# A change to a kernel

A Trainium2 kernel in raw Bass. Each change is traced through the code before it is run; then its result is given, and at the end why.

## The inputs

From the reference program:

~~~python
kernel_name = 'mk_cond_resid_d4_seqx_r4_10edf6'
~~~

The reference program's inputs, by name, type and shape:

~~~text
x: float32 [32, 64, 512]
itok_Bx257_0_4111: int32 [32, 257]
itok_B_37_3939: int32 [32]
itok_B_0_7: int32 [32]
itok_B_0_3: int32 [32]
itok_B_0_6: int32 [32]
L0_cond_Wq: float32 [512, 512]
L0_cond_Wk: float32 [256, 512]
L0_cond_Wv: float32 [256, 512]
L0_cond_Wo: float32 [512, 512]
L0_cond_q_norm_scale: float32 [64]
L0_cond_k_norm_scale: float32 [64]
L0_cond_k_blocks: float32 [4112, 4, 16, 64]
L0_cond_v_blocks: float32 [4112, 4, 16, 64]
L1_cond_weights: float32 [8, 64, 64]
L2_cond_W_base: float32 [512, 512]
L2_cond_Wt: float32 [512, 512]
L2_cond_A: float32 [4, 16, 512]
L2_cond_B_w: float32 [4, 512, 16]
L2_cond_Wp: float32 [512, 512]
L2_cond_scaling: float32 [4]
L3_cond_W: float32 [512, 512]
L3_cond_A: float32 [8, 16, 512]
L3_cond_Bm: float32 [8, 512, 16]
L3_cond_scalings: float32 [8]
~~~

## The kernel

This version passes the check below. Parts that the changes do not touch are left out, as marked.

~~~python
import concourse.bass as bass
from concourse import mybir
from contextlib import ExitStack
import numpy as np
NB, NT, D = 32, 64, 512
G, HD = 4, 64
BLOCK, WINDOW, NSLOT = 16, 256, 257
NPOOL = 16 * NSLOT
TILES = NB // 2
C = D // 128
WS = 21
NW = 5
WK = WS * BLOCK
CH = 3
KP = WK // CH
SP_ = KP // BLOCK
NE2, NE3, RANK = 4, 8, 16
NONE = 4096
NEG = 1.0e30
_WIDTHS = [[("ident", 128), ("diff", WK), ("negc", WK), ("inv", 32), ("tpos", 1), ("e2", 1), ("e3", 1),
            ("win", 1), ("toff", NW * BLOCK), ("code", 1)],
           [("order", NW * NW * NB), ("off", 1),
            ("spread", SP_ * KP), ("ones", NB)]]
CONST, NCONST = {}, [0, 0]
# ... lines 25 to 30 left out
    def put(name, a):
        k, c, w = CONST[name]
        t[k][:a.shape[0], c:c + w] = a.reshape(a.shape[0], w)
# ... lines 34 to 53 left out
class Tile:
    def __init__(self, j, c):
        self.j, self.c = j, c
    def n(self, per, plus):
        return self.j * (2 * per) + (per * self.c + plus)
    def part(self, u):
        return 2 * self.c + u
    def b(self, u, per, plus):
        return self.j * (4 * per) + (per * self.part(u) + plus)
    def ring(self, u):
        q, r = divmod(self.part(u), 4)
        return r, self.j * 48 + 48 * (q + 1)
def after(eng, sem, value):
    if not isinstance(value, int) or value > 0:
        eng.wait_ge(sem, value)
def build(nc, xt, xtok, kvrows, wkv, wq, wo, qs, ks, w1, wb, wt, a2t, b2t, wpt, s2, w3, a3t, b3t, s3,
          table, kvl, subj, ad2, ad3, const, constf, out):
    f32, i32, f16 = mybir.dt.float32, mybir.dt.int32, mybir.dt.float16
    ALU, ACT, AX = mybir.AluOpType, mybir.ActivationFunctionType, mybir.AxisListType.X
    ctx = ExitStack()
    with ctx:
        def sb(name, shape, dt=f32):
            return ctx.enter_context(nc.sbuf_tensor(name, shape, dt))
        def sem(name):
            return ctx.enter_context(nc.semaphore(name))
        newkv = nc.dram_tensor("newkv", [NB * NT + 1, 2 * G * HD], f32).ap()
        newkv_t = newkv[1:NB * NT + 1, :].rearrange("(n p) f -> n p f", p=128)
        cst = [sb("cst", [128, NCONST[0]]), sb("cst_few", [NB, NCONST[1]])]
        def con(name, rows=128):
            k, c, w = CONST[name]
            return cst[k][0:rows, c:c + w]
        ident = con("ident")
        wkv_s = sb("wkv_s", [128, C, 512])
        wq_s = sb("wq_s", [128, C, 512])
        wo_s = sb("wo_s", [128, C, 512])
        wb_s = sb("wb_s", [128, C, 512])
        w3_s = sb("w3_s", [128, C, 512])
        wide = sb("wide", [128, 2, C, 512])
        wt_s, wpt_s = wide[:, 0], wide[:, 1]
        flat = wide[:].rearrange("p a c n -> p (a c n)")
# ... lines 94 to 96 left out
        kv_s = [windows[0:KP, CH * 512 * i:CH * 512 * (i + 1)].rearrange("p (c n) -> p c n", c=CH) for i in range(4)]
        same = windows[0:NB, 0:NW * WS * NB // 2].bitcast(f16).rearrange("p (j n) -> p j n", j=NW)
        rows = windows[0:BLOCK, NW * WS * NB:(NW + 2) * WS * NB].rearrange("p (k n) -> p k n", k=2)
        a2_s = sb("a2_s", [128, C, 64])
        b2_s = sb("b2_s", [128, C, 64])
        a3_s = sb("a3_s", [128, C, 128])
        b3_s = sb("b3_s", [128, 512])
        down2 = sb("down2", [128, C, 64])
        up2 = sb("up2", [128, 512])
        scl2, scl3 = sb("scl2", [128, 1]), sb("scl3", [128, 1])
        idx2, idx3 = sb("idx2", [128, NB], i32), sb("idx3", [128, NB], i32)
# ... lines 108 to 112 left out
        limit = sb("limit", [128, NB])
        start = sb("start", [128, NB])
        pos = sb("pos", [128, TILES])
        ang = sb("ang", [128, TILES, 32])
        turns = sb("turns", [128, TILES, 32])
        rest = sb("rest", [128, TILES, 32])
        sinx = sb("sinx", [128, TILES, 32])
        nsinx = sb("nsinx", [128, TILES, 32])
        cosx = sb("cosx", [128, TILES, 32])
        nscale = {"q": sb("qscale", [128, 64]), "k": sb("kscale", [128, 64])}
        costab = {"q": sb("qcos", [128, TILES, 64]), "k": sb("kcos", [128, TILES, 64])}
        sintab = {"q": sb("qsin", [128, TILES, 64]), "k": sb("ksin", [128, TILES, 64])}
        kvc = sb("kvc", [NB, 2], i32)
        kvcf = sb("kvcf", [NB, 3])
        first_slot = sb("first_slot", [NB, 1], i32)
        blk_i = sb("blk_i", [NB, WS], i32)
        blk = sb("blk", [NB, WS])
        blkd = sb("blkd", [NB, WS, NB])
        blkrow = sb("blkrow", [NB, WS, NB])
        later = sb("later", [NB, NW, NW * NB], f16)
        wt_tok = sb("wt_tok", [NB, NW * BLOCK])
        wt_ge = sb("wt_ge", [NB, NW * BLOCK])
        cover = sb("cover", [NB, NW * BLOCK], f16)
        code = sb("code", [NB, NW * BLOCK])
        wcode = sb("wcode", [NB, NW * BLOCK], f16)
        none = sb("none", [BLOCK, WS * NB])
        down_t = sb("down_t", [64, 512])
        idx_all = sb("idx_all", [KP, NB, 2 * CH], i32)
        idx_b = [sb(f"idx_b{i}", [KP, 2 * CH], i32) for i in range(2)]
        xt_s = [sb(f"xt_s{i}", [128, C, 128]) for i in range(4)]
        kvo = [sb(f"kvo{i}", [128, 512]) for i in range(2)]
        nr = {}
        for w, h in (("q", 8), ("k", 4)):
            nr[w] = dict(sq=sb(w + "_sq", [128, h, 64]), ss=sb(w + "_ss", [128, h]), ms=sb(w + "_ms", [128, h]),
                         rstd=sb(w + "_rstd", [128, h]), n=sb(w + "_n", [128, h, 64]), t1=sb(w + "_t1", [128, h, 64]),
                         t2=sb(w + "_t2", [128, h, 64]))
        half = sb("half", [128, 8])
        kt_s = sb("kt_s", [128, 2, WK])
        qrot = sb("qrot", [128, 512])
        qz = sb("qz", [128, 2, 512])
        mask = [sb(f"mask{i}", [128, WK]) for i in range(2)]
        negmax = sb("negmax", [128, G])
        psum_p = [sb(f"psum_p{i}", [128, G]) for i in range(2)]
        rinv = [sb(f"rinv{i}", [128, G]) for i in range(2)]
        pt_s = [sb(f"pt_s{i}", [KP, CH, 128]) for i in range(G)]
        ot_s = sb("ot_s", [128, 4, 128])
        xtok_s = sb("xtok_s", [128, 512])
        x1 = sb("x1", [128, 512])
        w1raw = sb("w1raw", [128, 128])
        w1i = sb("w1i", [128, 128])
        x2t = sb("x2t", [128, C, 128])
        x3t = sb("x3t", [128, C, 128])
        z2m = sb("z2m", [128, 128])
        z3m = sb("z3m", [128, 128])
        xo = sb("xo", [128, 512])
        subj_s = sb("subj_s", [1, 2], i32)
        gb = [ctx.enter_context(nc.psum_tensor(f"gb{i}", [128, 512], f32)) for i in range(2)]
        sbk = [ctx.enter_context(nc.psum_tensor(f"sbk{i}", [128, 512], f32)) for i in range(2)]
        tb = [ctx.enter_context(nc.psum_tensor(f"tb{i}", [128, 512], f32)) for i in range(2)]
        ob = [ctx.enter_context(nc.psum_tensor(f"ob{i}", [128, 512], f32)) for i in range(2)]
        names = """row0_stored l_const l_few l_table l_kvc l_kv l_scale l_wq l_wo l_wb l_w3 l_low3 l_up l_ad
            set_dve blk_ready zeroed tab_ready sin_done slot_ready scale_ready qtab_ready
            blkd_ready blkrow_mm blkrow_ev covered later_ready lose_mm  wcode_ready win_mm rows_ready
            idx_mm idx_ready down_mm down_ev downt_mm downt_ev up_mm up_ev w_ident
            ka_mm k_sq k_copied k_ss k_ms k_rstd k_t2 k_n k_rot
            q_mm q_sq q_ss q_ms q_rstd q_n q_t2 q_rot qt_mm qz_ready l_xq
            kt_mm kt_ev s_mm mask_band mask_start mask_ready negs_ready exp_done rinv_ready prob_ready
            pt_mm pt_ev pv_mm ot_ev idx_copied
            wo_mm x1_ready l_xtok l_subj l_w1 w1i_ready l1_mm x2_ready z2_mm z2_ready x3_mm x3_ready
            z3_mm z3_ready out_mm xo_ready stored""".split()
        S = {n: sem(n) for n in names}
        l_wkv = [sem(f"l_wkv{i}") for i in range(C)]
        l_xt = [sem(f"l_xt{i}") for i in range(4)]
        kv_stored = [sem(f"kv_stored{i}") for i in range(2)]
        kv_old = [sem(f"kv_old{i}") for i in range(4)]
        kv_new = [sem(f"kv_new{i}") for i in range(4)]
        block = ctx.enter_context(nc.Block())
        def wait_alone(eng, *waits):
            waits = [(sem, v if isinstance(v, int) else eng.snap(eng.to_reg(v)))
                     for sem, v in waits if not isinstance(v, int) or v > 0]
            if waits:
                eng.wait_ge(S["l_const"], 16)
                for sem, v in waits:
                    eng.wait_ge(sem, v)
        HALF_A = TILES // 2
        def tables(eng, w):
            lo, hi = (nscale[w][:, 32 * a:32 * a + 32].unsqueeze(1).to_broadcast([128, TILES, 32]) for a in (0, 1))
            return [eng.tensor_tensor(costab[w][:, :, 0:32], cosx[:], lo, ALU.mult),
                    eng.tensor_tensor(costab[w][:, :, 32:64], cosx[:], hi, ALU.mult),
                    eng.tensor_tensor(sintab[w][:, :, 32:64], sinx[:], lo, ALU.mult),
                    eng.tensor_tensor(sintab[w][:, :, 0:32], nsinx[:], hi, ALU.mult)]
        @block.sync
        def _(sp):
            def load_xt(n, i):
                sp.dma_start(xt_s[i][:], xt[n]).then_inc(l_xt[i], 16)
            load_xt(0, 0)
            for c in range(C):
                sp.dma_start(wkv_s[:, c], wkv[:, c]).then_inc(l_wkv[c], 16)
            for i in range(1, 4):
                load_xt(i, i)
            for w, src in (("q", qs), ("k", ks)):
                sp.dma_start(nscale[w][:], src.partition_broadcast(128)).then_inc(S["l_scale"], 16)
            def store_kv(n, i):
                sp.wait_ge(S["k_rot"], n + 1)
                sp.dma_start(newkv_t[n], kvo[i][:]).then_inc(kv_stored[i], 16)
            pieces = [(w[:, c], src[:, c], name) for w, src, name in
                      ((wq_s, wq, "l_wq"), (wb_s, wb, "l_wb"), (w3_s, w3, "l_w3"), (wt_s, wt, "l_up"), (wpt_s, wpt, "l_up"),
                       (wo_s, wo, "l_wo")) for c in range(C)]
            pieces += [(a2_s[:], a2t, "l_up"), (b2_s[:], b2t, "l_up"), (a3_s[:], a3t, "l_low3"), (b3_s[:], b3t, "l_low3")]
            each = -(-len(pieces) // (TILES - 4))
            for n in range(TILES):
                if n < TILES - 4:
                    sp.wait_ge(S["ka_mm"], n + 1)
                    load_xt(n + 4, n % 4)
                store_kv(n, n % 2)
                if n == 0:
                    sp.dma_start(ot_s[:], xt[0]).then_inc(S["l_xq"], 16)
                for dst, src, name in pieces[n * each:(n + 1) * each]:
                    sp.dma_start(dst, src).then_inc(S[name], 16)
            def load_xq(n, before):
                after(sp, S["q_mm"], before)
                sp.dma_start(xt_s[0][:], xt[n]).then_inc(S["l_xq"], 16)
            def tile(t, first, last):
                if not last:
                    load_xq(t.n(1, 1), t.n(1, 1))
                after(sp, S["x1_ready"], t.n(1, 0))
                sp.dma_start(xtok_s[:], xtok[t.n(1, 0)]).then_inc(S["l_xtok"], 16)
                sp.dma_start(subj_s[:], subj[t.n(1, 0)]).then_inc(S["l_subj"], 16)
                after(sp, S["w1i_ready"], t.n(1, 0))
                wait_alone(sp, (S["l_subj"], t.n(16, 16)))
                for u in range(2):
                    s = sp.value_load(subj_s[0:1, u:u + 1], min_val=0, max_val=7)
                    sp.dma_start(w1raw[64 * u:64 * u + 64, 64 * u:64 * u + 64], w1[s]).then_inc(S["l_w1"], 16)
                if not first:
                    sp.wait_ge(S["xo_ready"], t.n(1, 0))
                    sp.dma_start(out[t.n(1, -1)], xo[:]).then_inc(S["stored"], 16)
            sp.wait_ge(S["ka_mm"], TILES)
            sp.wait_ge(S["zeroed"], 1)
            tile(Tile(0, 0), True, False)
            with sp.Fori(0, TILES // 2 - 1) as j:
                for c in (1, 2):
                    tile(Tile(j, c), False, False)
            tile(Tile(TILES // 2 - 1, 1), False, True)
            sp.wait_ge(S["xo_ready"], TILES)
            sp.dma_start(out[TILES - 1], xo[:]).then_inc(S["stored"], 16)
            sp.wait_ge(S["stored"], 16 * (TILES + 1))
        @block.gpsimd
        def _(pool):
            nc.gpsimd.dma_start(kvc[:, 0:1], kvl.rearrange("(b a) -> b a", a=1)).then_inc(S["l_kvc"], 16)
            nc.gpsimd.memset(half[:], -0.5)
            nc.gpsimd.memset(qz[:], 0.0)
            nc.gpsimd.memset(up2[:], 0.0)
            nc.gpsimd.memset(z2m[:], 0.0)
            nc.gpsimd.memset(w1raw[:], 0.0).then_inc(S["zeroed"], 1)
            pool.wait_ge(S["zeroed"], 1)
            nc.gpsimd.dma_start(newkv[0:1, :], up2[127:128, :]).then_inc(S["row0_stored"], 16)
            def root(w, h, value):
                pool.wait_ge(S[w + "_ms"], value)
                nc.gpsimd.tensor_tensor(nr[w]["rstd"][:], nr[w]["ms"][:], half[:, 0:h], ALU.pow).then_inc(S[w + "_rstd"], 1)
            P = nc.gpsimd
            pool.wait_ge(S["slot_ready"], 1)
# ... lines 274 to 281 left out
            for n in range(4):
                root("k", 4, n + 1)
            pool.wait_ge(S["scale_ready"], 1)
            pool.wait_ge(S["sin_done"], 1)
            tables(P, "q")[-1].then_inc(S["qtab_ready"], 1)
            for n in range(4, HALF_A):
                root("k", 4, n + 1)
            for name, w in (("l_wb", wb_s), ("l_w3", w3_s)):
                pool.wait_ge(S[name], 16 * C)
                for c in range(C):
                    d = w[:, c, 128 * c:128 * c + 128]
                    last = nc.gpsimd.tensor_tensor(d, d, ident, ALU.add)
            last.then_inc(S["w_ident"], 1)
            root("q", 8, 1)
            def copy_index(t, u, k):
                i = (t.part(u) + k) % 2
                n = t.b(u, 1, k)
                src = idx_all[:, n:n + 1, :] if isinstance(n, int) else idx_all[:, bass.ds(n, 1), :]
                nc.gpsimd.tensor_copy(idx_b[i][:], src.rearrange("p a k -> p (a k)")).then_inc(S["idx_copied"], 1)
            def gather(t, u, k, new):
                r, done = t.ring(u + k)
                i = (t.part(u) + k) % 2
                for c in range(CH):
                    nc.gpsimd.indirect_dma_start(
                        kv_s[r][:, c, :], None, newkv if new else kvrows,
                        bass.IndirectOffsetOnAxis(ap=idx_b[i][:, new * CH + c:new * CH + c + 1], axis=0),
                        bounds_check=NB * NT if new else NPOOL * BLOCK - 1, oob_is_err=False,
                    ).then_inc((kv_new if new else kv_old)[r], 16)
            t0 = Tile(0, 0)
            def gather_first(k):
                copy_index(t0, 0, k)
                pool.wait_ge(S["idx_copied"], k + 1)
                gather(t0, 0, k, 0)
            pool.wait_ge(S["idx_ready"], 1)
            gather_first(0)
            with pool.Fori(HALF_A, TILES) as i:
                root("k", 4, i + 1)
            def lay_over(t, u, k):
                r, done = t.ring(u + k)
                wait_alone(pool, (kv_old[r], done))
                gather(t, u, k, 1)
            def norm(t, u, k):
# ... lines 324 to 331 left out
                nc.gpsimd.tensor_tensor(w1i[:], w1raw[:], ident, ALU.add).then_inc(S["w1i_ready"], 1)
# ... lines 333 to 369 left out
        def _(act):
# ... lines 371 to 380 left out
            def key_tile(n, i, free):
                act.wait_ge(S["ka_mm"], n + 1)
                after(act, S["k_ss"], n)
                nc.scalar.activation(nr["k"]["sq"][:], gb[i][:, 0:256].rearrange("p (g d) -> p g d", g=G),
                                     ACT.Square).then_inc(S["k_sq"], 1)
                after(act, kv_stored[i], free)
                nc.scalar.activation(kvo[i][:], gb[i][:], ACT.Copy).then_inc(S["k_copied"], 1)
            def square(n, bank):
                act.wait_ge(S["q_mm"], n)
                nc.scalar.activation(nr["q"]["sq"][:], bank[:].rearrange("p (h d) -> p h d", h=8),
                                     ACT.Square).then_inc(S["q_sq"], 1)
            def queries(n, used, bank):
                act.wait_ge(S["qt_mm"], n)
                after(act, S["s_mm"], used)
                for h in range(2):
                    nc.scalar.activation(qz[64 * h:64 * h + 64, h], bank[64 * h:64 * h + 64, :],
                                         ACT.Copy).then_inc(S["qz_ready"], 1)
            for n in range(4):
                key_tile(n, n % 2, 16 * (n // 2))
            HW = WS * NB // 2
            def evac(dst, src, ready, done):
                act.wait_ge(S[ready], 1)
                nc.scalar.activation(dst, src, ACT.Copy).then_inc(S[done], 1)
# ... lines 404 to 407 left out
                key_tile(n, n % 2, 16 * (n // 2))
            square(1, sbk[0])
            evac(idx_all[:], tb[0][0:KP, 0:2 * CH * NB].rearrange("p (k b) -> p b k", b=NB), "idx_mm", "idx_ready")
            with act.Fori(HALF_A // 2, TILES // 2) as j:
                for i in range(2):
                    key_tile(j * 2 + i, i, j * 16)
            act.wait_ge(S["zeroed"], 1)
            queries(1, 0, sbk[1])
            evac(down_t[:], tb[1][0:64, :], "down_mm", "down_ev")
            evac(up2[0:64, :], ob[0][0:64, :], "up_mm", "up_ev")
            evac(down2[:], ob[1][:, 0:C * 64].rearrange("p (c r) -> p c r", c=C), "downt_mm", "downt_ev")
            def exps(t, u, k, g):
                i = (t.part(u) + k) % 2
                act.wait_ge(S["negs_ready"], t.b(u, 4, 4 * k + g + 1))
                after(act, S["pt_mm"], t.b(u, 4, 4 * (k - 2) + g + 1))
                nc.scalar.activation(prob[i][:, g, :], neg_s[:, g, :], ACT.Exp, bias=negmax[:, g:g + 1], scale=-1.0,
                                     accum_out=psum_p[i][:, g:g + 1]).then_inc(S["exp_done"], 1)
# ... lines 425 to 429 left out
            def attn_out(t, u):
                act.wait_ge(S["pv_mm"], t.b(u, 2, 2))
                after(act, S["wo_mm"], t.n(1, 0))
                nc.scalar.activation(ot_s[:, :, 64 * u:64 * u + 64],
                                     ob[u][:, 0:256].rearrange("p (k t) -> p k t", k=4), ACT.Copy).then_inc(S["ot_ev"], 1)
            def evac(src, dst, ready, value, done):
                act.wait_ge(S[ready], value)
                nc.scalar.activation(dst, src, ACT.Copy).then_inc(S[done], 1)
            def layer1(t):
                evac(gb[1][:].rearrange("p (c t) -> p c t", c=C), x2t[:], "l1_mm", t.n(1, 0), "x2_ready")
            def layer2(t):
                evac(gb[1][:].rearrange("p (c t) -> p c t", c=C), x3t[:], "x3_mm", t.n(1, 0), "x3_ready")
            def layer3(t):
                act.wait_ge(S["out_mm"], t.n(1, 0))
                act.wait_ge(S["stored"], t.n(16, 0))
                nc.scalar.activation(xo[:], gb[0][:], ACT.Copy).then_inc(S["xo_ready"], 1)
            def tile(t, first, last):
                exps(t, 0, 1, 0)
                probs_t(t, 0, 0)
                exps(t, 0, 1, 1)
                probs_t(t, 0, 1)
                exps(t, 0, 1, 2)
                exps(t, 0, 1, 3)
                if not last:
                    square(t.n(1, 2), gb[0])
                if not first:
                    layer1(t)
                probs_t(t, 0, 2)
                probs_t(t, 0, 3)
                if not first:
                    layer2(t)
                attn_out(t, 0)
                if not last:
                    queries(t.n(1, 2), t.b(1, 4, 4), gb[1])
                if not first:
                    layer3(t)
                probs_t(t, 1, 0)
                probs_t(t, 1, 1)
                if not last:
                    exps(t, 1, 1, 0)
                    exps(t, 1, 1, 1)
                probs_t(t, 1, 2)
                probs_t(t, 1, 3)
                if not last:
                    exps(t, 1, 1, 2)
                attn_out(t, 1)
                if not last:
                    exps(t, 1, 1, 3)
# ... lines 478 to 490 left out
        def _(dve):
# ... lines 492 to 496 left out
            V = nc.vector
# ... lines 498 to 519 left out
            MAGIC = 1.5 * 2.0 ** 23
# ... lines 521 to 538 left out
                def done(step):
                    return S[w + "_" + step]
# ... lines 541 to 562 left out
            def key_tile(n, i):
                k = kvo[i][:, 0:256].rearrange("p (g d) -> p g d", g=G)
                norm_rotate("k", 4, k, k, n, n + 1)
# ... lines 566 to 582 left out
            HW = WS * NB // 2
# ... lines 584 to 596 left out
            def query_tile(t, plus, between, bank):
                norm_rotate("q", 8, bank[:].rearrange("p (h d) -> p h d", h=8), qrot[:].rearrange("p (h d) -> p h d", h=8),
                            t.n(1, plus), t.n(1, plus + 1), between=between,
                            gate=lambda: after(dve, S["qt_mm"], t.n(1, plus)))
# ... lines 601 to 606 left out
            def make_mask(t, u, k):
                m = mask[(t.part(u) + k) % 2]
                n = t.b(u, 1, k)
                col = (lambda a: a[:, n:n + 1]) if isinstance(n, int) else (lambda a: a[:, bass.ds(n, 1)])
                V.scalar_tensor_tensor(m[:], con("diff"), col(band), con("diff"), ALU.subtract, ALU.mult).then_inc(S["mask_band"], 1)
                dve.wait_ge(S["mask_band"], t.b(u, 1, k + 1))
                V.scalar_tensor_tensor(m[:], con("negc"), col(start), m[:], ALU.add, ALU.max).then_inc(S["mask_start"], 1)
                dve.wait_ge(S["mask_start"], t.b(u, 1, k + 1))
                V.tensor_scalar(m[:], m[:], col(limit), -NEG, ALU.is_gt, ALU.mult).then_inc(S["mask_ready"], 1)
            def keys_t(t, u, k):
                for p in range(2):
                    dve.wait_ge(S["kt_mm"], t.b(u, 2, 2 * k + p + 1))
                    after(dve, S["s_mm"], t.b(u, 4, 4 * k - 2 + 2 * p))
                    V.tensor_copy(kt_s[:, p, :], tb[p][:, 0:WK]).then_inc(S["kt_ev"], 1)
            def scores(t, u, k):
                dve.wait_ge(S["mask_ready"], t.b(u, 1, k + 1))
                for g in range(G):
                    wait_alone(dve, (S["s_mm"], t.b(u, 4, 4 * k + g + 1)),
                               (S["exp_done"], t.b(u, 4, 4 * (k - 1) + g + 1)))
                    V.tensor_tensor_reduce(out=neg_s[:, g, :], in0=sbk[g % 2][:, 0:WK], in1=mask[(t.part(u) + k) % 2][:],
                                           scale=-1.0 / 16, scalar=3.0e38, op0=ALU.add, op1=ALU.min,
                                           accum_out=negmax[:, g:g + 1]).then_inc(S["negs_ready"], 1)
            def inverse(t, u, k):
                i = (t.part(u) + k) % 2
                for p in range(2):
                    dve.wait_ge(S["exp_done"], t.b(u, 4, 4 * k + 2 * p + 2))
                    V.reciprocal(rinv[i][:, 2 * p:2 * p + 2], psum_p[i][:, 2 * p:2 * p + 2]).then_inc(S["rinv_ready"], 1)
            def attn_residual(t):
                dve.wait_ge(S["wo_mm"], t.n(1, 0))
                dve.wait_ge(S["l_xtok"], t.n(16, 0))
                V.tensor_tensor(x1[:], gb[0][:], xtok_s[:], ALU.add).then_inc(S["x1_ready"], 1)
            def pick(t, z, ready, picks, rows_, bank, done):
                dve.wait_ge(S[ready], t.n(1, 0))
                n = t.n(2, -2)
                p = picks[0:rows_, n:n + 2] if isinstance(n, int) else picks[0:rows_, bass.ds(n, 2)]
                V.tensor_tensor(z[0:rows_, :].rearrange("p (u t) -> p u t", u=2),
                                ob[bank][0:rows_, 0:128].rearrange("p (u t) -> p u t", u=2),
                                p.unsqueeze(2).to_broadcast([rows_, 2, 64]), ALU.mult).then_inc(S[done], 1)
            def tile(t, first, last):
                keys_t(t, 0, 1)
                make_mask(t, 0, 1)
                if not first:
                    attn_residual(t)
                scores(t, 0, 1)
                inverse(t, 0, 1)
                def between():
                    if not first:
                        pick(t, z2m, "z2_mm", pick2, 64, 1, "z2_ready")
                    if not last:
                        make_mask(t, 1, 1)
                if last:
                    between()
                else:
                    query_tile(t, 1, between, gb[0])
                    keys_t(t, 1, 1)
                if not first:
                    pick(t, z3m, "z3_mm", pick3, 128, 1, "z3_ready")
                if not last:
                    scores(t, 1, 1)
                    inverse(t, 1, 1)
            t0 = Tile(0, 0)
            make_mask(t0, 0, 0)
            keys_t(t0, 0, 0)
            scores(t0, 0, 0)
# ... lines 671 to 675 left out
            tile(Tile(TILES // 2 - 1, 1), False, True)
            end = Tile(TILES // 2, 0)
            attn_residual(end)
            pick(end, z2m, "z2_mm", pick2, 64, 1, "z2_ready")
            pick(end, z3m, "z3_mm", pick3, 128, 1, "z3_ready")
        @block.tensor
        def _(pe):
            mm = nc.tensor.matmul
            def dense(bank, lhs, rhs, more=None):
                for c in range(C):
                    last = mm(bank, lhs(c), rhs(c), start=(c == 0), stop=(c == C - 1 and more is None))
                return last
            def key_tile(r, rounds, free):
                i = r % 2
                pe.wait_ge(l_xt[r], rounds)
                after(pe, S["k_copied"], free)
                dense(gb[i][:], lambda c: xt_s[r][:, c, :], lambda c: wkv_s[:, c, :]).then_inc(S["ka_mm"], 1)
            def queries(loads, bank, xt_sb):
                pe.wait_ge(S["l_xq"], loads)
                dense(bank[:], lambda c: xt_sb[:, c, :], lambda c: wq_s[:, c, :]).then_inc(S["q_mm"], 1)
# ... lines 696 to 708 left out
            HW = WS * NB // 2
# ... lines 710 to 752 left out
            def keys_t(t, u, k):
                r, done = t.ring(u + k)
                pe.wait_ge(kv_new[r], done)
                for p in range(2):
                    after(pe, S["pt_ev"], t.b(u, 4, 4 * (k - 2) + 3 + p))
                    for c in range(CH):
                        last = nc.tensor.transpose(tb[p][:, KP * c:KP * c + KP], kv_s[r][:, c, 128 * p:128 * p + 128],
                                                   ident[0:KP, 0:KP])
                    last.then_inc(S["kt_mm"], 1)
            def scores(t, u, k, heads):
                if (t.part(u) + k) % 2 == 0 and heads[0] == 0:
                    pe.wait_ge(S["qz_ready"], t.n(2, 2 * ((u + k) // 2) + 2))
                for g in heads:
                    p, h = g // 2, g % 2
                    pe.wait_ge(S["kt_ev"], t.b(u, 2, 2 * k + p + 1))
                    after(pe, S["negs_ready"], t.b(u, 4, 4 * k + g - 1))
                    v = (u + k) % 2
                    mm(sbk[g % 2][:, 0:WK], qz[:, h, 256 * p + 128 * v:256 * p + 128 * v + 128], kt_s[:, p, :],
                       start=True, stop=True).then_inc(S["s_mm"], 1)
# ... lines 772 to 793 left out
            def project(t):
                pe.wait_ge(S["ot_ev"], t.b(0, 1, 0))
                dense(gb[0][:], lambda c: ot_s[:, c, :], lambda c: wo_s[:, c, :]).then_inc(S["wo_mm"], 1)
            def layer1(t, queries_in_bank):
                pe.wait_ge(S["x1_ready"], t.n(1, 0))
                pe.wait_ge(S["w1i_ready"], t.n(1, 0))
                if queries_in_bank:
                    pe.wait_ge(S["qz_ready"], t.n(2, 2))
                for c in range(C):
                    last = mm(gb[1][:, 128 * c:128 * c + 128], x1[:, 128 * c:128 * c + 128], w1i[:], start=True, stop=True)
                last.then_inc(S["l1_mm"], 1)
            def ranks2(t):
                pe.wait_ge(S["x2_ready"], t.n(1, 0))
                dense(ob[1][0:64, 0:128], lambda c: down2[:, c, :], lambda c: x2t[:, c, :]).then_inc(S["z2_mm"], 1)
            def layer2(t):
                for k in range(C):
                    o = gb[1][:, 128 * k:128 * k + 128]
                    dense(o, lambda c: wb_s[:, c, 128 * k:128 * k + 128], lambda c: x2t[:, c, :], more=True)
                    if k == 0:
                        pe.wait_ge(S["z2_ready"], t.n(1, 0))
                    last = mm(o, up2[:, 128 * k:128 * k + 128], z2m[:], start=False, stop=True)
                last.then_inc(S["x3_mm"], 1)
            def ranks3(t):
                pe.wait_ge(S["x3_ready"], t.n(1, 0))
                dense(ob[1][:, 0:128], lambda c: a3_s[:, c, :], lambda c: x3t[:, c, :]).then_inc(S["z3_mm"], 1)
            def layer3(t, queries_in_bank):
                if queries_in_bank:
                    pe.wait_ge(S["q_t2"], t.n(1, 2))
                dense(gb[0][:], lambda c: x3t[:, c, :], lambda c: w3_s[:, c, :], more=True)
                pe.wait_ge(S["z3_ready"], t.n(1, 0))
                mm(gb[0][:], z3m[:], b3_s[:], start=False, stop=True).then_inc(S["out_mm"], 1)
            def tile(t, first, last):
                keys_t(t, 0, 1)
                if not first:
                    project(t)
                scores(t, 0, 1, (0, 1))
                probs_t(t, 0, 0, False)
                probs_t(t, 0, 1, False)
                scores(t, 0, 1, (2, 3))
                if not last:
                    if not first:
                        pe.wait_ge(S["x1_ready"], t.n(1, 0))
                    else:
                        pe.wait_ge(S["k_copied"], TILES)
                    queries(t.n(16, 32), gb[0], xt_s[0])
                if not first:
                    layer1(t, True)
                values(t, 0, 0)
                probs_t(t, 0, 2, False)
                probs_t(t, 0, 3, False)
                if not first:
                    ranks2(t)
                    layer2(t)
                values(t, 0, 1)
                if not last:
                    keys_t(t, 1, 1)
                if not first:
                    ranks3(t)
                if not last:
                    queries_t(t.n(1, 2), gb[1])
                if not first:
                    layer3(t, not last)
                probs_t(t, 1, 0, last)
                probs_t(t, 1, 1, last)
                if not last:
                    scores(t, 1, 1, (0, 1))
                values(t, 1, 0)
                probs_t(t, 1, 2, last)
                probs_t(t, 1, 3, last)
                if not last:
                    scores(t, 1, 1, (2, 3))
                values(t, 1, 1)
            pe.wait_ge(S["idx_ready"], 1)
            pe.wait_ge(S["downt_ev"], 1)
            pe.wait_ge(S["up_ev"], 1)
            pe.wait_ge(S["w_ident"], 1)
            pe.wait_ge(S["l_wo"], 16 * C)
            pe.wait_ge(S["l_low3"], 32)
            keys_t(Tile(0, 0), 0, 0)
            scores(Tile(0, 0), 0, 0, range(G))
            tile(Tile(0, 0), True, False)
# ... lines 875 to 885 left out
def kernel(x, itok_Bx257_0_4111, itok_B_37_3939, itok_B_0_7, itok_B_0_3, itok_B_0_6,
# ... lines 887 to 891 left out
    def chunks(a):
        a = np.asarray(a)
        return np.ascontiguousarray(a.reshape(-1, 128, a.shape[1]).transpose(1, 0, 2))
    x = np.asarray(x)
    xf = x.reshape(TILES, 128, D)
    wq = np.asarray(L0_cond_Wq).T.reshape(D, 2, 2, 2, HD)
# ... lines 898 to 905 left out
        wq=chunks(wq.transpose(0, 1, 3, 2, 4).reshape(D, 512)),
# ... lines 907 to 909 left out
        wb=chunks(np.asarray(L2_cond_W_base).T),
        wt=chunks(L2_cond_Wt),
        a2t=chunks(np.asarray(L2_cond_A).reshape(NE2 * RANK, D).T),
        b2t=chunks(np.asarray(L2_cond_B_w).transpose(1, 0, 2).reshape(D, NE2 * RANK)),
        wpt=chunks(np.asarray(L2_cond_Wp).T),
        s2=np.repeat(np.asarray(L2_cond_scaling), RANK)[:, None],
        w3=chunks(np.asarray(L3_cond_W).T),
        a3t=chunks(np.asarray(L3_cond_A).reshape(NE3 * RANK, D).T),
        b3t=np.ascontiguousarray(np.asarray(L3_cond_Bm).transpose(0, 2, 1).reshape(NE3 * RANK, D)),
# ... lines 919 to 927 left out
    args = {n: nc.dram_tensor(n + "_dram", a.shape, mybir.dt.from_np(a.dtype), kind="ExternalInput").ap()
            for n, a in arrays.items()}
    out = nc.dram_tensor("out_dram", (TILES, 128, D), mybir.dt.float32, kind="ExternalOutput").ap()
# ... lines 931 to 934 left out
~~~

## The check

Each version is built for the chip and then run in the instruction-level simulator with its race detector on. The run must end, and the outputs must be finite and agree with the reference within bounds. A version can fail by a data race, a semaphore race, a deadlock, NaN or inf, wrong values, a read of memory that it has not written, or a refusal by the build. The simulator fills memory that was never written with NaN and refuses most reads of bytes that still belong to an earlier tile.

## Change 1, to the kernel above

~~~diff
--- before.py
+++ after.py
@@ -15,6 +15,7 @@
 KP = WK // CH
 SP_ = KP // BLOCK
 NE2, NE3, RANK = 4, 8, 16
+STAGES = 3
 NONE = 4096
 NEG = 1.0e30
 _WIDTHS = [[("ident", 128), ("diff", WK), ("negc", WK), ("inv", 32), ("tpos", 1), ("e2", 1), ("e3", 1),
@@ -68,7 +69,7 @@
         eng.wait_ge(sem, value)
 def build(nc, xt, xtok, kvrows, wkv, wq, wo, qs, ks, w1, wb, wt, a2t, b2t, wpt, s2, w3, a3t, b3t, s3,
           table, kvl, subj, ad2, ad3, const, constf, out):
-    f32, i32, f16 = mybir.dt.float32, mybir.dt.int32, mybir.dt.float16
+    f32, i32, f16, f32r = mybir.dt.float32, mybir.dt.int32, mybir.dt.float16, mybir.dt.float32r
     ALU, ACT, AX = mybir.AluOpType, mybir.ActivationFunctionType, mybir.AxisListType.X
     ctx = ExitStack()
     with ctx:
@@ -83,11 +84,8 @@
             k, c, w = CONST[name]
             return cst[k][0:rows, c:c + w]
         ident = con("ident")
-        wkv_s = sb("wkv_s", [128, C, 512])
         wq_s = sb("wq_s", [128, C, 512])
         wo_s = sb("wo_s", [128, C, 512])
-        wb_s = sb("wb_s", [128, C, 512])
-        w3_s = sb("w3_s", [128, C, 512])
         wide = sb("wide", [128, 2, C, 512])
         wt_s, wpt_s = wide[:, 0], wide[:, 1]
         flat = wide[:].rearrange("p a c n -> p (a c n)")
@@ -97,11 +95,7 @@
         kv_s = [windows[0:KP, CH * 512 * i:CH * 512 * (i + 1)].rearrange("p (c n) -> p c n", c=CH) for i in range(4)]
         same = windows[0:NB, 0:NW * WS * NB // 2].bitcast(f16).rearrange("p (j n) -> p j n", j=NW)
         rows = windows[0:BLOCK, NW * WS * NB:(NW + 2) * WS * NB].rearrange("p (k n) -> p k n", k=2)
-        a2_s = sb("a2_s", [128, C, 64])
-        b2_s = sb("b2_s", [128, C, 64])
-        a3_s = sb("a3_s", [128, C, 128])
         b3_s = sb("b3_s", [128, 512])
-        down2 = sb("down2", [128, C, 64])
         up2 = sb("up2", [128, 512])
         scl2, scl3 = sb("scl2", [128, 1]), sb("scl3", [128, 1])
         idx2, idx3 = sb("idx2", [128, NB], i32), sb("idx3", [128, NB], i32)
@@ -113,59 +107,73 @@
         limit = sb("limit", [128, NB])
         start = sb("start", [128, NB])
         pos = sb("pos", [128, TILES])
-        ang = sb("ang", [128, TILES, 32])
-        turns = sb("turns", [128, TILES, 32])
-        rest = sb("rest", [128, TILES, 32])
-        sinx = sb("sinx", [128, TILES, 32])
-        nsinx = sb("nsinx", [128, TILES, 32])
-        cosx = sb("cosx", [128, TILES, 32])
         nscale = {"q": sb("qscale", [128, 64]), "k": sb("kscale", [128, 64])}
-        costab = {"q": sb("qcos", [128, TILES, 64]), "k": sb("kcos", [128, TILES, 64])}
-        sintab = {"q": sb("qsin", [128, TILES, 64]), "k": sb("ksin", [128, TILES, 64])}
+        costab = {"q": sb("qcos", [128, TILES, 64])}
+        sintab = {"q": sb("qsin", [128, TILES, 64])}
         kvc = sb("kvc", [NB, 2], i32)
         kvcf = sb("kvcf", [NB, 3])
         first_slot = sb("first_slot", [NB, 1], i32)
         blk_i = sb("blk_i", [NB, WS], i32)
         blk = sb("blk", [NB, WS])
-        blkd = sb("blkd", [NB, WS, NB])
-        blkrow = sb("blkrow", [NB, WS, NB])
-        later = sb("later", [NB, NW, NW * NB], f16)
-        wt_tok = sb("wt_tok", [NB, NW * BLOCK])
-        wt_ge = sb("wt_ge", [NB, NW * BLOCK])
         cover = sb("cover", [NB, NW * BLOCK], f16)
         code = sb("code", [NB, NW * BLOCK])
         wcode = sb("wcode", [NB, NW * BLOCK], f16)
-        none = sb("none", [BLOCK, WS * NB])
-        down_t = sb("down_t", [64, 512])
         idx_all = sb("idx_all", [KP, NB, 2 * CH], i32)
         idx_b = [sb(f"idx_b{i}", [KP, 2 * CH], i32) for i in range(2)]
-        xt_s = [sb(f"xt_s{i}", [128, C, 128]) for i in range(4)]
-        kvo = [sb(f"kvo{i}", [128, 512]) for i in range(2)]
+        xt_s = [sb("xt_s0", [128, C, 128])]
         nr = {}
         for w, h in (("q", 8), ("k", 4)):
             nr[w] = dict(sq=sb(w + "_sq", [128, h, 64]), ss=sb(w + "_ss", [128, h]), ms=sb(w + "_ms", [128, h]),
                          rstd=sb(w + "_rstd", [128, h]), n=sb(w + "_n", [128, h, 64]), t1=sb(w + "_t1", [128, h, 64]),
                          t2=sb(w + "_t2", [128, h, 64]))
         half = sb("half", [128, 8])
-        kt_s = sb("kt_s", [128, 2, WK])
         qrot = sb("qrot", [128, 512])
         qz = sb("qz", [128, 2, 512])
-        mask = [sb(f"mask{i}", [128, WK]) for i in range(2)]
         negmax = sb("negmax", [128, G])
         psum_p = [sb(f"psum_p{i}", [128, G]) for i in range(2)]
         rinv = [sb(f"rinv{i}", [128, G]) for i in range(2)]
+        ot_s = sb("ot_s", [128, 4, 128])
+        w1raw = sb("w1raw", [128, 128])
+        z2m = sb("z2m", [128, 128])
+        subj_s = sb("subj_s", [1, 2], i32)
+        wb_s = [sb(f"wb_{w}", [128, C, 512], f32r) for w in ("hi", "lo")]
+        w3_s = [sb(f"w3_{w}", [128, C, 512], f32r) for w in ("hi", "lo")]
+        a3_s = [sb(f"a3_{w}", [128, C, 128], f32r) for w in ("hi", "lo")]
+        down2 = [sb(f"down2_{w}", [128, C, 128], f32r) for w in ("hi", "lo")]
+        early_ctx = ctx.enter_context(ExitStack())
+        def early(name, shape, dt=f32):
+            return early_ctx.enter_context(nc.sbuf_tensor(name, shape, dt))
+        ang = early("ang", [128, TILES, 32])
+        turns = early("turns", [128, TILES, 32])
+        rest = early("rest", [128, TILES, 32])
+        sinx = early("sinx", [128, TILES, 32])
+        nsinx = early("nsinx", [128, TILES, 32])
+        cosx = early("cosx", [128, TILES, 32])
+        blkd = early("blkd", [NB, WS, NB])
+        blkrow = early("blkrow", [NB, WS, NB])
+        later = early("later", [NB, NW, NW * NB], f16)
+        wt_tok = early("wt_tok", [NB, NW * BLOCK])
+        wt_ge = early("wt_ge", [NB, NW * BLOCK])
+        none = early("none", [BLOCK, WS * NB])
+        down_t = early("down_t", [64, 512])
+        wkv_s = early("wkv_s", [128, C, 512])
+        a2_s = early("a2_s", [128, C, 64])
+        b2_s = early("b2_s", [128, C, 64])
+        kvo = [early(f"kvo{i}", [128, 512]) for i in range(2)]
+        costab["k"], sintab["k"] = early("kcos", [128, TILES, 64]), early("ksin", [128, TILES, 64])
+        xt_s += [early(f"xt_s{i}", [128, C, 128]) for i in range(1, 4)]
+        stage = [early(f"stage{i}", [128, 512]) for i in range(STAGES)]
+        early_ctx.close()
+        kt_s = sb("kt_s", [128, 2, WK])
+        mask = [sb(f"mask{i}", [128, WK]) for i in range(2)]
         pt_s = [sb(f"pt_s{i}", [KP, CH, 128]) for i in range(G)]
-        ot_s = sb("ot_s", [128, 4, 128])
         xtok_s = sb("xtok_s", [128, 512])
         x1 = sb("x1", [128, 512])
-        w1raw = sb("w1raw", [128, 128])
         w1i = sb("w1i", [128, 128])
-        x2t = sb("x2t", [128, C, 128])
-        x3t = sb("x3t", [128, C, 128])
-        z2m = sb("z2m", [128, 128])
+        x2t = [sb(f"x2t_{w}", [128, C, 128], f32r) for w in ("hi", "lo")]
+        x3t = [sb(f"x3t_{w}", [128, C, 128], f32r) for w in ("hi", "lo")]
         z3m = sb("z3m", [128, 128])
         xo = sb("xo", [128, 512])
-        subj_s = sb("subj_s", [1, 2], i32)
         gb = [ctx.enter_context(nc.psum_tensor(f"gb{i}", [128, 512], f32)) for i in range(2)]
         sbk = [ctx.enter_context(nc.psum_tensor(f"sbk{i}", [128, 512], f32)) for i in range(2)]
         tb = [ctx.enter_context(nc.psum_tensor(f"tb{i}", [128, 512], f32)) for i in range(2)]
@@ -173,12 +181,12 @@
         names = """row0_stored l_const l_few l_table l_kvc l_kv l_scale l_wq l_wo l_wb l_w3 l_low3 l_up l_ad
             set_dve blk_ready zeroed tab_ready sin_done slot_ready scale_ready qtab_ready
             blkd_ready blkrow_mm blkrow_ev covered later_ready lose_mm  wcode_ready win_mm rows_ready
-            idx_mm idx_ready down_mm down_ev downt_mm downt_ev up_mm up_ev w_ident
+            idx_mm idx_ready down_mm down_ev downt_mm downt_ev up_mm up_ev l_stage diag_added split_hi split_lo down2_hi
             ka_mm k_sq k_copied k_ss k_ms k_rstd k_t2 k_n k_rot
             q_mm q_sq q_ss q_ms q_rstd q_n q_t2 q_rot qt_mm qz_ready l_xq
             kt_mm kt_ev s_mm mask_band mask_start mask_ready negs_ready exp_done rinv_ready prob_ready
             pt_mm pt_ev pv_mm ot_ev idx_copied
-            wo_mm x1_ready l_xtok l_subj l_w1 w1i_ready l1_mm x2_ready z2_mm z2_ready x3_mm x3_ready
+            wo_mm x1_ready l_xtok l_subj l_w1 w1i_ready l1_mm x2_hi x2_ready z2_mm z2_ready x3_mm x3_hi x3_ready
             z3_mm z3_ready out_mm xo_ready stored""".split()
         S = {n: sem(n) for n in names}
         l_wkv = [sem(f"l_wkv{i}") for i in range(C)]
@@ -194,6 +202,8 @@
                 eng.wait_ge(S["l_const"], 16)
                 for sem, v in waits:
                     eng.wait_ge(sem, v)
+        splits = [(w[0][:, c], w[1][:, c], src[:, c], c) for w, src in ((wb_s, wb), (w3_s, w3)) for c in range(C)]
+        splits.append(tuple(w[:].rearrange("p c r -> p (c r)") for w in a3_s) + (a3t.rearrange("p c r -> p (c r)"), None))
         HALF_A = TILES // 2
         def tables(eng, w):
             lo, hi = (nscale[w][:, 32 * a:32 * a + 32].unsqueeze(1).to_broadcast([128, TILES, 32]) for a in (0, 1))
@@ -216,9 +226,9 @@
                 sp.wait_ge(S["k_rot"], n + 1)
                 sp.dma_start(newkv_t[n], kvo[i][:]).then_inc(kv_stored[i], 16)
             pieces = [(w[:, c], src[:, c], name) for w, src, name in
-                      ((wq_s, wq, "l_wq"), (wb_s, wb, "l_wb"), (w3_s, w3, "l_w3"), (wt_s, wt, "l_up"), (wpt_s, wpt, "l_up"),
+                      ((wq_s, wq, "l_wq"), (wt_s, wt, "l_up"), (wpt_s, wpt, "l_up"),
                        (wo_s, wo, "l_wo")) for c in range(C)]
-            pieces += [(a2_s[:], a2t, "l_up"), (b2_s[:], b2t, "l_up"), (a3_s[:], a3t, "l_low3"), (b3_s[:], b3t, "l_low3")]
+            pieces += [(a2_s[:], a2t, "l_up"), (b2_s[:], b2t, "l_up"), (b3_s[:], b3t, "l_low3")]
             each = -(-len(pieces) // (TILES - 4))
             for n in range(TILES):
                 if n < TILES - 4:
@@ -227,6 +237,11 @@
                 store_kv(n, n % 2)
                 if n == 0:
                     sp.dma_start(ot_s[:], xt[0]).then_inc(S["l_xq"], 16)
+                i = n - 5
+                if 0 <= i < len(splits):
+                    if i >= STAGES:
+                        sp.wait_ge(S["split_lo"], i - STAGES + 1)
+                    sp.dma_start(stage[i % STAGES][:], splits[i][2]).then_inc(S["l_stage"], 16)
                 for dst, src, name in pieces[n * each:(n + 1) * each]:
                     sp.dma_start(dst, src).then_inc(S[name], 16)
             def load_xq(n, before):
@@ -263,6 +278,8 @@
             nc.gpsimd.memset(qz[:], 0.0)
             nc.gpsimd.memset(up2[:], 0.0)
             nc.gpsimd.memset(z2m[:], 0.0)
+            for w in range(2):
+                nc.gpsimd.memset(down2[w][:].bitcast(f32), 0.0)
             nc.gpsimd.memset(w1raw[:], 0.0).then_inc(S["zeroed"], 1)
             pool.wait_ge(S["zeroed"], 1)
             nc.gpsimd.dma_start(newkv[0:1, :], up2[127:128, :]).then_inc(S["row0_stored"], 16)
@@ -286,12 +303,6 @@
             tables(P, "q")[-1].then_inc(S["qtab_ready"], 1)
             for n in range(4, HALF_A):
                 root("k", 4, n + 1)
-            for name, w in (("l_wb", wb_s), ("l_w3", w3_s)):
-                pool.wait_ge(S[name], 16 * C)
-                for c in range(C):
-                    d = w[:, c, 128 * c:128 * c + 128]
-                    last = nc.gpsimd.tensor_tensor(d, d, ident, ALU.add)
-            last.then_inc(S["w_ident"], 1)
             root("q", 8, 1)
             def copy_index(t, u, k):
                 i = (t.part(u) + k) % 2
@@ -312,10 +323,24 @@
                 copy_index(t0, 0, k)
                 pool.wait_ge(S["idx_copied"], k + 1)
                 gather(t0, 0, k, 0)
+            def add_identity(i):
+                raw, c = stage[i % STAGES], splits[i][3]
+                pool.wait_ge(S["l_stage"], 16 * (i + 1))
+                if c is not None:
+                    d = raw[:, 128 * c:128 * c + 128]
+                    P.tensor_tensor(d, d, ident, ALU.add).then_inc(S["diag_added"], 1)
+            def split_low(i):
+                hi, lo, _, _ = splits[i]
+                pool.wait_ge(S["split_hi"], i + 1)
+                P.tensor_tensor(lo, stage[i % STAGES][:], hi.bitcast(f32), ALU.subtract).then_inc(S["split_lo"], 1)
+            add_identity(0)
             pool.wait_ge(S["idx_ready"], 1)
             gather_first(0)
-            with pool.Fori(HALF_A, TILES) as i:
-                root("k", 4, i + 1)
+            for n in range(HALF_A, TILES):
+                root("k", 4, n + 1)
+                split_low(n - HALF_A)
+                add_identity(n - HALF_A + 1)
+            split_low(len(splits) - 1)
             def lay_over(t, u, k):
                 r, done = t.ring(u + k)
                 wait_alone(pool, (kv_old[r], done))
@@ -408,14 +433,19 @@
                 key_tile(n, n % 2, 16 * (n // 2))
             square(1, sbk[0])
             evac(idx_all[:], tb[0][0:KP, 0:2 * CH * NB].rearrange("p (k b) -> p b k", b=NB), "idx_mm", "idx_ready")
-            with act.Fori(HALF_A // 2, TILES // 2) as j:
-                for i in range(2):
-                    key_tile(j * 2 + i, i, j * 16)
+            def split_high(i):
+                act.wait_ge(S["l_stage"], 16 * (i + 1))
+                act.wait_ge(S["diag_added"], min(i + 1, 2 * C))
+                nc.scalar.activation(splits[i][0], stage[i % STAGES][:], ACT.Copy).then_inc(S["split_hi"], 1)
+            for n in range(HALF_A, TILES):
+                key_tile(n, n % 2, 16 * (n // 2))
+                split_high(n - HALF_A)
+            split_high(len(splits) - 1)
             act.wait_ge(S["zeroed"], 1)
             queries(1, 0, sbk[1])
             evac(down_t[:], tb[1][0:64, :], "down_mm", "down_ev")
             evac(up2[0:64, :], ob[0][0:64, :], "up_mm", "up_ev")
-            evac(down2[:], ob[1][:, 0:C * 64].rearrange("p (c r) -> p c r", c=C), "downt_mm", "downt_ev")
+            evac(down2[0][:, :, 0:64], ob[1][:, 0:C * 64].rearrange("p (c r) -> p c r", c=C), "downt_mm", "down2_hi")
             def exps(t, u, k, g):
                 i = (t.part(u) + k) % 2
                 act.wait_ge(S["negs_ready"], t.b(u, 4, 4 * k + g + 1))
@@ -436,9 +466,9 @@
                 act.wait_ge(S[ready], value)
                 nc.scalar.activation(dst, src, ACT.Copy).then_inc(S[done], 1)
             def layer1(t):
-                evac(gb[1][:].rearrange("p (c t) -> p c t", c=C), x2t[:], "l1_mm", t.n(1, 0), "x2_ready")
+                evac(gb[1][:].rearrange("p (c t) -> p c t", c=C), x2t[0][:], "l1_mm", t.n(1, 0), "x2_hi")
             def layer2(t):
-                evac(gb[1][:].rearrange("p (c t) -> p c t", c=C), x3t[:], "x3_mm", t.n(1, 0), "x3_ready")
+                evac(gb[1][:].rearrange("p (c t) -> p c t", c=C), x3t[0][:], "x3_mm", t.n(1, 0), "x3_hi")
             def layer3(t):
                 act.wait_ge(S["out_mm"], t.n(1, 0))
                 act.wait_ge(S["stored"], t.n(16, 0))
@@ -635,6 +665,10 @@
                 dve.wait_ge(S["wo_mm"], t.n(1, 0))
                 dve.wait_ge(S["l_xtok"], t.n(16, 0))
                 V.tensor_tensor(x1[:], gb[0][:], xtok_s[:], ALU.add).then_inc(S["x1_ready"], 1)
+            def split(t, bank, x, hi, done):
+                dve.wait_ge(S[hi], t.n(1, 0))
+                V.tensor_tensor(x[1][:], bank[:].rearrange("p (c t) -> p c t", c=C), x[0][:].bitcast(f32),
+                                ALU.subtract).then_inc(S[done], 1)
             def pick(t, z, ready, picks, rows_, bank, done):
                 dve.wait_ge(S[ready], t.n(1, 0))
                 n = t.n(2, -2)
@@ -651,6 +685,7 @@
                 inverse(t, 0, 1)
                 def between():
                     if not first:
+                        split(t, gb[1], x2t, "x2_hi", "x2_ready")
                         pick(t, z2m, "z2_mm", pick2, 64, 1, "z2_ready")
                     if not last:
                         make_mask(t, 1, 1)
@@ -660,10 +695,14 @@
                     query_tile(t, 1, between, gb[0])
                     keys_t(t, 1, 1)
                 if not first:
+                    split(t, gb[1], x3t, "x3_hi", "x3_ready")
                     pick(t, z3m, "z3_mm", pick3, 128, 1, "z3_ready")
                 if not last:
                     scores(t, 1, 1)
                     inverse(t, 1, 1)
+            dve.wait_ge(S["down2_hi"], 1)
+            V.tensor_tensor(down2[1][:, :, 0:64], ob[1][:, 0:C * 64].rearrange("p (c r) -> p c r", c=C),
+                            down2[0][:, :, 0:64].bitcast(f32), ALU.subtract).then_inc(S["downt_ev"], 1)
             t0 = Tile(0, 0)
             make_mask(t0, 0, 0)
             keys_t(t0, 0, 0)
@@ -676,7 +715,9 @@
             tile(Tile(TILES // 2 - 1, 1), False, True)
             end = Tile(TILES // 2, 0)
             attn_residual(end)
+            split(end, gb[1], x2t, "x2_hi", "x2_ready")
             pick(end, z2m, "z2_mm", pick2, 64, 1, "z2_ready")
+            split(end, gb[1], x3t, "x3_hi", "x3_ready")
             pick(end, z3m, "z3_mm", pick3, 128, 1, "z3_ready")
         @block.tensor
         def _(pe):
@@ -684,6 +725,12 @@
             def dense(bank, lhs, rhs, more=None):
                 for c in range(C):
                     last = mm(bank, lhs(c), rhs(c), start=(c == 0), stop=(c == C - 1 and more is None))
+                return last
+            def dense3(bank, lhs, rhs, more=False):
+                for c in range(C):
+                    for a, b in ((0, 0), (0, 1), (1, 0)):
+                        last = mm(bank, lhs(a, c), rhs(b, c), start=(c == 0 and a == b),
+                                  stop=(c == C - 1 and a == 1 and not more))
                 return last
             def key_tile(r, rounds, free):
                 i = r % 2
@@ -804,22 +851,22 @@
                 last.then_inc(S["l1_mm"], 1)
             def ranks2(t):
                 pe.wait_ge(S["x2_ready"], t.n(1, 0))
-                dense(ob[1][0:64, 0:128], lambda c: down2[:, c, :], lambda c: x2t[:, c, :]).then_inc(S["z2_mm"], 1)
+                dense3(ob[1][:, 0:128], lambda p, c: down2[p][:, c, :], lambda p, c: x2t[p][:, c, :]).then_inc(S["z2_mm"], 1)
             def layer2(t):
                 for k in range(C):
                     o = gb[1][:, 128 * k:128 * k + 128]
-                    dense(o, lambda c: wb_s[:, c, 128 * k:128 * k + 128], lambda c: x2t[:, c, :], more=True)
+                    dense3(o, lambda p, c: wb_s[p][:, c, 128 * k:128 * k + 128], lambda p, c: x2t[p][:, c, :], more=True)
                     if k == 0:
                         pe.wait_ge(S["z2_ready"], t.n(1, 0))
                     last = mm(o, up2[:, 128 * k:128 * k + 128], z2m[:], start=False, stop=True)
                 last.then_inc(S["x3_mm"], 1)
             def ranks3(t):
                 pe.wait_ge(S["x3_ready"], t.n(1, 0))
-                dense(ob[1][:, 0:128], lambda c: a3_s[:, c, :], lambda c: x3t[:, c, :]).then_inc(S["z3_mm"], 1)
+                dense3(ob[1][:, 0:128], lambda p, c: a3_s[p][:, c, :], lambda p, c: x3t[p][:, c, :]).then_inc(S["z3_mm"], 1)
             def layer3(t, queries_in_bank):
                 if queries_in_bank:
                     pe.wait_ge(S["q_t2"], t.n(1, 2))
-                dense(gb[0][:], lambda c: x3t[:, c, :], lambda c: w3_s[:, c, :], more=True)
+                dense3(gb[0][:], lambda p, c: x3t[p][:, c, :], lambda p, c: w3_s[p][:, c, :], more=True)
                 pe.wait_ge(S["z3_ready"], t.n(1, 0))
                 mm(gb[0][:], z3m[:], b3_s[:], start=False, stop=True).then_inc(S["out_mm"], 1)
             def tile(t, first, last):
@@ -866,9 +913,9 @@
             pe.wait_ge(S["idx_ready"], 1)
             pe.wait_ge(S["downt_ev"], 1)
             pe.wait_ge(S["up_ev"], 1)
-            pe.wait_ge(S["w_ident"], 1)
+            pe.wait_ge(S["split_lo"], len(splits))
             pe.wait_ge(S["l_wo"], 16 * C)
-            pe.wait_ge(S["l_low3"], 32)
+            pe.wait_ge(S["l_low3"], 16)
             keys_t(Tile(0, 0), 0, 0)
             scores(Tile(0, 0), 0, 0, range(G))
             tile(Tile(0, 0), True, False)
~~~

### Trace

1. Hunks in order.
- `STAGES = 3` and `f32r` are added.
- `wkv_s`, `wb_s`, `w3_s`, `a2_s`, `b2_s`, `a3_s`, `down2`, the angle tables, index scratch, `kvo`, `kcos`/`ksin` and `xt_s1..3` move. `wb_s`, `w3_s`, `a3_s` and `down2` become hi/lo f32r pairs. `early_ctx` is closed before `kt_s`, `mask`, `pt_s`, `xtok_s`, `x1`, `w1i`, `x2t`, `x3t`, `z3m`, `xo` are allocated.
- Semaphores `l_stage diag_added split_hi split_lo down2_hi x2_hi x3_hi` are added and `w_ident` goes.
- `splits` has 4 + 4 + 1 = 9 entries.
- SP: `pieces` shrinks and stage loads are issued at n = 5..13.
- Pool: `down2` memset, `add_identity`, `split_low`, unrolled key roots.
- ACT: `split_high`, unrolled key tiles, hi evacuations. DVE: `split` and the `down2` low half.
- PE: `dense3`, waits on `split_lo` 9 and `l_low3` 16.

2. Space. Permanent growth in bytes per partition: wb 8192, w3 8192, a3 2048, down2 3072, and early `stage` 6144, together 27648. Old late-set buffers now overlaid: kt_s 2688, mask 2688, pt_s 6144, xtok 2048, x1 2048, w1i 512, one x2t and one x3t 4096, z3m 512, xo 2048 = 22784. Net peak growth is 4864 bytes. Some allocation lines are left out, so no total can be formed.

3. Overlay. Early offsets: ang 0, turns 2048, rest 4096, sinx 6144, nsinx 8192, cosx 10240, blkd 12288, blkrow 14976, later 17664, wt_tok 19264, wt_ge 19584, none 19904, down_t 22592, wkv_s 24640. Late offsets: kt_s 0, mask 2688, pt_s 5376, xtok_s 11520, x1 13568, w1i 15616, x2t 16128, x3t 20224, z3m 24320, xo 24832, end 26880. Can the `xtok_s` load hit `cosx` while Pool still reads it in `tables(P, "q")`? SP passed `k_rot` 16 through `store_kv`; those rotations need Pool roots issued after the tables, and Pool is FIFO per core. That closes. `blkd` against `xtok_s` depends on the PE placement of `blkrow_mm`, which is left out. `xo` over `wkv_s` is written only after `out_mm`, long after the key matmuls. `x3t` over `down_t` comes after `downt_ev`, for which PE waits.

4. Does the staging loop deadlock? SP issues stage 0, 1, 2 at n = 5, 6, 7. At n = 8 it waits `split_lo` ≥ 1. Pool gives this in its loop trip n = 8, after `root("k", 4, 9)`; it needs `split_hi` 1, from ACT after `key_tile(8)`. SP already waited `k_rot` 9 at n = 8, so that root ran. At n = 13 SP loads split 8 and waits `split_lo` ≥ 6; Pool's trip 13 ends `split_low(5)`, giving 6. Pool's trip 15 calls `add_identity(8)` on `l_stage` 144, loaded at SP's n = 13. `diag_added` stops at 8, and ACT waits `min(9, 8)`. No cycle.

5. Do the shrunken pieces delay `l_up`? There are 16 + 3 = 19 pieces, 2 per trip. `wq` still lands in trips 0 and 1; `a2_s` and `b2_s` are entries 16 and 17, in trip 8, the same trip as before (24 / 3). They now stand behind the `split_lo` wait of step 4, which needs nothing from `l_up` by the printed lines. Closed.

6. Is each stage wait tied to one load? The load line is `sp.dma_start(stage[i % STAGES][:], splits[i][2]).then_inc(S["l_stage"], 16)`, one semaphore for all three buffers. Pool waits `pool.wait_ge(S["l_stage"], 16 * (i + 1))`; ACT waits the same. Take i = 0: Pool reaches `add_identity(0)` only after `root("k", 4, 8)` and `root("q", 8, 1)`. SP issues load 1 at n = 6, gated by `ka_mm` 7 and `k_rot` 7, and load 2 at n = 7, gated by `k_rot` 8. Neither gate follows from anyone having waited for `l_stage` 16, since the only waiters for it are Pool's `add_identity(0)` and ACT's `split_high(0)` after `key_tile(8)`.

7. So loads 0, 1 and 2 can be in flight while Pool waits for 16. The Trainium skill's DMA page states that a DMA's increment is made of pieces from up to 16 engines, that completion is not FIFO per issuing engine, and that two in-flight DMAs on one semaphore can let a wait pass before the earlier has landed; it asks for one semaphore per in-flight slot. Sixteen counts can thus be made partly from load 1 while part of `stage[0]` is still missing.

8. Does a later gate repair it? A middle trip, i = 4: SP issues load 4 at n = 9 after `split_lo` ≥ 2. Load 3 was issued at n = 8 after `split_lo` ≥ 1. Pool's wait for load 3, value 64, is in its trip n = 10. `split_lo` 2 proves only that split 1 was consumed, so loads 3 and 4 overlap at that wait. Only the last value, 144, has no load behind it. Elsewhere, other semaphores with intermediate waits are kept per buffer (`l_xt[i]`, `kv_stored[i]`, `l_wkv[c]`) or gated so that one round is outstanding (`l_xtok` by `x1_ready`, `l_xq` by `q_mm`). `l_stage` has neither protection.

9. Stage buffer reuse: `split_lo` i−2 orders the Pool read, and `split_hi` orders the ACT read before it. Closed apart from step 7.

10. `x2t`/`x3t` and `gb[1]`: ACT writes hi, `x2_hi`; DVE reads the bank and hi, writes lo, `x2_ready`; PE's `ranks2` waits `x2_ready` before `layer2` writes `gb[1]`. `ranks3` waits `x3_ready` before `queries_t` writes `gb[1]`. DVE's x3 split stands after `keys_t(t, 1, 1)`, and PE issues that before `ranks3`, so no cycle. The next hi write waits `l1_mm`, behind PE's earlier reads.

11. `down2`: Pool clears both halves before `zeroed`, and ACT waits `zeroed` before its evacuation. DVE follows on `down2_hi`, PE on `downt_ev`. `ranks2` now writes all 128 partitions of `ob[1]`; the earlier attention data there was read before `ot_ev`, which `project` waits for. In `dense3` only c = 0, (0,0) starts the group, and the term (1,0) of the last c closes it unless `more` is set. Operands are f32r on both sides; the Trainium skill does not say whether a cleared f32 view is acceptable as an f32r source.

12. Weighing. The shared `l_stage` is met first, at Pool's wait for 16, with loads 1 and 2 unordered against it; this holds by the structure of the program. The resulting read of partly landed `stage[0]` is a consequence of the same fault. The builder's view of f32r and the SBUF total are lesser risks. The forecast is a semaphore race on `l_stage`.

Verdict before the run: it fails with a semaphore race (chance of passing: 12 in 100).

### Result

The version failed with a semaphore race.

~~~text
SemaphoreRace: Pool (I-399) waits for semaphore $139 l_stage >= 16, which can be met by SP (I-97) (incremented it to 16) and also by SP (I-111) (incremented it to 48): on hardware the wait may pass after either.
~~~

## Trying a fix

Steps 6 and 7 found it: Pool I-399 is `add_identity(0)`'s wait for `l_stage` 16; SP I-97 is load 0 and I-111, reaching 48, load 2. A repair must give each stage buffer its own semaphore, with counts per round in both waiters.

~~~diff
--- before.py
+++ after.py
@@ -182,5 +182,5 @@
             set_dve blk_ready zeroed tab_ready sin_done slot_ready scale_ready qtab_ready
             blkd_ready blkrow_mm blkrow_ev covered later_ready lose_mm  wcode_ready win_mm rows_ready
-            idx_mm idx_ready down_mm down_ev downt_mm downt_ev up_mm up_ev l_stage diag_added split_hi split_lo down2_hi
+            idx_mm idx_ready down_mm down_ev downt_mm downt_ev up_mm up_ev diag_added split_hi split_lo down2_hi
             ka_mm k_sq k_copied k_ss k_ms k_rstd k_t2 k_n k_rot
             q_mm q_sq q_ss q_ms q_rstd q_n q_t2 q_rot qt_mm qz_ready l_xq
@@ -191,4 +191,5 @@
         S = {n: sem(n) for n in names}
         l_wkv = [sem(f"l_wkv{i}") for i in range(C)]
+        l_stage = [sem(f"l_stage{i}") for i in range(STAGES)]
         l_xt = [sem(f"l_xt{i}") for i in range(4)]
         kv_stored = [sem(f"kv_stored{i}") for i in range(2)]
@@ -242,5 +243,5 @@
                     if i >= STAGES:
                         sp.wait_ge(S["split_lo"], i - STAGES + 1)
-                    sp.dma_start(stage[i % STAGES][:], splits[i][2]).then_inc(S["l_stage"], 16)
+                    sp.dma_start(stage[i % STAGES][:], splits[i][2]).then_inc(l_stage[i % STAGES], 16)
                 for dst, src, name in pieces[n * each:(n + 1) * each]:
                     sp.dma_start(dst, src).then_inc(S[name], 16)
@@ -326,5 +327,5 @@
             def add_identity(i):
                 raw, c = stage[i % STAGES], splits[i][3]
-                pool.wait_ge(S["l_stage"], 16 * (i + 1))
+                pool.wait_ge(l_stage[i % STAGES], 16 * (i // STAGES + 1))
                 if c is not None:
                     d = raw[:, 128 * c:128 * c + 128]
@@ -435,5 +436,5 @@
             evac(idx_all[:], tb[0][0:KP, 0:2 * CH * NB].rearrange("p (k b) -> p b k", b=NB), "idx_mm", "idx_ready")
             def split_high(i):
-                act.wait_ge(S["l_stage"], 16 * (i + 1))
+                act.wait_ge(l_stage[i % STAGES], 16 * (i // STAGES + 1))
                 act.wait_ge(S["diag_added"], min(i + 1, 2 * C))
                 nc.scalar.activation(splits[i][0], stage[i % STAGES][:], ACT.Copy).then_inc(S["split_hi"], 1)
~~~

Load i + 3 is the next increment on the same semaphore, and SP issues it only after `split_lo` i + 1, which follows both Pool's and ACT's wait for load i. Each buffer ends at 48, so no wait exceeds its supply. Two more semaphores are used. The remaining risk is a fault that this one hid: the overlay of early and late buffers against left-out readers, or the f32r operands. That risk is moderate. Chance of passing: 83 in 100.

The patched version passed the check.

The run confirms the per-buffer semaphores and counts; the patched version was not run on a chip. It cures the fault and gives up no overlap: up to three stage loads may still be in flight. The try's "A repair must give each stage buffer its own semaphore" is too strict, since holding each load back until both waits for the one before it have passed would also serve, at the cost of that overlap.

## Why change 1 failed

The deciding rule is in the Trainium skill's DMA page: up to 16 engines finish independently, so a sum taken over DMAs in flight together can meet a wait meant for the first. Before the change, `wb_s` and `w3_s` were protected by a wait for the full `16 * C`, and `a3_s` by a wait for the full 32 on `l_low3`. A chip could read stale data here: the skill reports stale partitions measured on trn2 with this pattern.

The trace in hindsight. The forecast was right, by the right cause. Steps 6 and 7 decided it and hold. Recounted: 9 splits, final count 144, load 4 issued after `split_lo` 2 while the wait for 64 stands in Pool's trip 10, and net growth 27648 − 22784 = 4864 bytes. The pass of the patched version shows that the build accepts the f32r operands and the space, and settles for the simulator the staging order, the overlay and the `gb[1]` exchange. Step 2 could form no total and step 3 left `blkd` open, both because of left-out lines.

To carry over. When several DMA loads share a semaphore, take each wait for less than the final count and look at the increments that it does not count. Each must be ordered after that wait, or after the increments that the wait counts. If one is ordered after neither, the wait does not identify its load, even when buffer reuse is gated correctly.
